# A change to a kernel

A Trainium2 kernel in raw Bass. Each change is traced through the code before it is run; then its result is given, and at the end why.

## The inputs

The reference program's inputs, by name, type and shape:

~~~text
x: float32 [4, 512, 512]
ctx_512: float32 [4, 512, 128]
L0_xattn_q_norm_w: float32 [512]
L0_xattn_k_norm_w: float32 [128]
L0_xattn_w_out: float32 [512, 512]
L0_ffn_W_router: float32 [512, 8]
L0_ffn_W_gate: float32 [512, 1376]
L0_ffn_W_up: float32 [512, 1376]
L0_ffn_W_down: float32 [1376, 512]
L0_ffn_sA_gate: float32 [512, 8]
L0_ffn_sB_gate: float32 [8, 1376]
L0_ffn_sA_up: float32 [512, 8]
L0_ffn_sB_up: float32 [8, 1376]
L0_ffn_sA_down: float32 [1376, 8]
L0_ffn_sB_down: float32 [8, 512]
L0_ffn_A_gate: float32 [8, 512, 8]
L0_ffn_B_gate: float32 [8, 8, 1376]
L0_ffn_A_up: float32 [8, 512, 8]
L0_ffn_B_up: float32 [8, 8, 1376]
L0_ffn_A_down: float32 [8, 1376, 8]
L0_ffn_B_down: float32 [8, 8, 512]
L0_ffn_expert_bias: float32 [8]
L1_xattn_W_k: float32 [128, 128]
L1_xattn_b_k: float32 [128]
L1_xattn_ln_gamma: float32 [512]
L1_xattn_ln_beta: float32 [512]
L1_ffn_router_w: float32 [64, 512]
L1_ffn_w_gate: float32 [64, 512, 192]
L1_ffn_w_up: float32 [64, 512, 192]
L1_ffn_w_down: float32 [64, 192, 512]
~~~

## The kernel

This version passes the check below. Parts that the changes do not touch are left out, as marked.

~~~python
import concourse.bass as bass
from concourse import mybir
F32 = mybir.dt.float32
F32R = mybir.dt.float32r
BF16 = mybir.dt.bfloat16
U32 = mybir.dt.uint32
ALU = mybir.AluOpType
ACT = mybir.ActivationFunctionType
AX = mybir.AxisListType.X
P = 128
B, T, C = 4, 512, 512
NT = T // P
KC = C // P
H, G = 16, 4
HPG = H // G
HD = C // H
CKV = G * HD
ROT = HD // 2
E0, R0 = 8, 8
LR = R0 * (E0 + 1)
DFF = 1376
NF = -(-DFF // P)
PJ = E0 + 2 * LR
WBG = KC * 2 * P
WBU, WD = WBG + P, WBG + 2 * P
WAD = WD + C
WCOLS = WAD + LR
E1, K1, F1, CAP = 64, 8, 192, 128
FH = F1 // 2
NTOK = B * T
ROWS = NTOK + P
HROW = C + E1
ABSENT = -3.0e38
EPS_LN, EPS_RMS, EPS_SIM = 1e-5, 1e-5, 1e-6
class Chain:
    def __init__(self, engine, sem, per, base=0):
        self.engine, self.sem, self.per, self.base, self.n = engine, sem, per, base, 0
    def __call__(self, instruction):
        self.n += 1
        instruction.then_inc(self.sem, 1)
        self.engine.wait_ge(self.sem, self.base + self.n)
    def post(self, instruction):
        self.n += 1
        instruction.then_inc(self.sem, 1)
        return self.n
    def need(self, n):
        self.engine.wait_ge(self.sem, self.base + n)
    def end(self):
        assert self.n == self.per, (self.sem, self.n, self.per)
def build(nc, x, ctx_in, w, out, hx):
    place = {"at": 16896}
    def sb(name, shape, dt=F32):
        size = 1
        for s in shape[1:]:
            size *= s
        size = -(-size * mybir.dt.size(dt) // 32) * 32
        t = nc.alloc_sbuf_tensor_at(name, shape, dt, offset=place["at"])
        place["at"] += size
        assert place["at"] <= 229344, (name, place["at"])
        return t
    def sem(name):
        return nc.alloc_semaphore(name)
    PS = nc.alloc_psum_tensor("PS", [P, 8 * 512], F32)
    def bank(i, a=0, b=512, parts=P):
        return PS[0:parts, i * 512 + a:i * 512 + b]
# ... lines 66 to 73 left out
    KEYS = [sb(f"KEYS{i}", [E1, CAP + T]) for i in range(2)]
    LST = sb("LST", [E1, CAP])
    next8 = sb("next8", [E1, 8])
    mhalf = sb("mhalf", [P, 8])
    IDX = sb("IDX", [P, E1], U32)
# ... lines 79 to 97 left out
    X = sb("X", [P, NT, C])
    XIN = sb("XIN", [P, NT, C])
    CTX = sb("CTX", [P, NT, CKV])
    KVT = sb("KVT", [P, T])
    KV = sb("KV", [P, NT, CKV])
    V8 = sb("V8", [P, NT, HPG * (P + HD)])
    ST6 = sb("ST6", [P, NT, 6])
    MV = sb("MV", [P, NT, 2])
    sm = [sb(f"sm{i}", [P, NT]) for i in range(6)]
    XN = sb("XN", [P, NT, C])
    QR = sb("QR", [P, NT, C])
    KR = sb("KR", [P, NT, CKV])
    FST6 = sb("FST6", [P, 2 * NT, 6])
    FMV = sb("FMV", [P, 2 * NT, 2])
    fvar, finv = sb("fvar", [P, 2 * NT]), sb("finv", [P, 2 * NT])
    fvar2, fscale, fms = sb("fvar2", [P, NT]), sb("fscale", [P, NT]), sb("fms", [P, NT])
    XW, QA, QB = XN[:, 0, :], XN[:, 1, :], XN[:, 2, :]
    FIRST_QAB = ((QA, QB), (X[:, 0, :], X[:, 1, :]))
    region = place["at"]
    OTH = sb("OTH", [P, KC, T], F32R)
    OTL = sb("OTL", [P, KC, T], F32R)
    Y = sb("Y", [P, NT, T])
    HN = sb("HN", [P, NT, HROW])
    KS = sb("KS", [P, NT, P])
    QS = [sb(f"QS{n}", [P, NT, P]) for n in range(HPG)]
    KST = sb("KST", [P, T], F32R)
    QST = [sb(f"QST{n}", [P, T], F32R) for n in range(HPG)]
    NM = sb("NM", [P, NT * HPG])
    NM2 = sb("NM2", [P, P])
    RM = sb("RM", [P, T], F32R)
    SUMS = sb("SUMS", [P, T])
    UN = sb("UN", [P, T])
    RD = sb("RD", [P, NT * HPG])
    RDB = sb("RDB", [P, NT * HPG, HD])
    PT = sb("PT", [P, 10, P * HPG])
    OT = sb("OT", [P, G, T])
    pt_at = [0, 4, 7, 9]
    def PTj(j):
        return PT[:, pt_at[j]:pt_at[j] + NT - j, :].rearrange("p a b -> p (a b)").rearrange(
            "p (n q) -> p n q", n=HPG)
    place["at"] = region
    XTH = sb("XTH", [P, KC, T], F32R)
    XTL = sb("XTL", [P, KC, T], F32R)
    WRAW = [sb(f"WRAW{s}", [P, WCOLS]) for s in range(2)]
    WHI = [sb(f"WHI{s}", [P, WCOLS], F32R) for s in range(2)]
    WLO = [sb(f"WLO{s}", [P, WCOLS], F32R) for s in range(2)]
    SIL = sb("SIL", [P, T])
    HID = sb("HID", [P, T])
    HH = [sb(f"HH{s}", [P, T], F32R) for s in range(2)]
    HL = [sb(f"HL{s}", [P, T], F32R) for s in range(2)]
    LG = sb("LG", [P, NT, 2, LR])
    LXH = sb("LXH", [LR, 2, T], F32R)
    LXL = sb("LXL", [LR, 2, T], F32R)
    LDH = sb("LDH", [LR, T], F32R)
    LDL = sb("LDL", [LR, T], F32R)
    r8 = [sb(f"r8_{i}", [P, NT, E0]) for i in range(4)]
    top2 = sb("top2", [P, NT, 8])
    WX = sb("WX", [P, NT, LR])
    WXT = sb("WXT", [LR, T])
    LD = sb("LD", [LR, T])
    place["at"] = region
    XTF = sb("XTF", [P, KC, T])
    OT1 = sb("OT1", [P, T])
    SC = sb("SC", [P, NT, E1])
    SR = sb("SR", [P, NT, E1])
    MK = sb("MK", [P, NT, E1])
# ... lines 164 to 178 left out
    ZR = sb("ZR", [P, HROW])
    assert place["at"] <= region + 2 * KC * T * 4 + (T + HROW) * NT * 4
    def cols(g, width, at=0, n=None):
        n = width if n is None else n
        return slice(g * width + at, g * width + at + n) if isinstance(g, int) else bass.ds(g * width + at, n)
    def span(e, n):
        return slice(e * n, (e + 1) * n) if isinstance(e, int) else bass.ds(e * n, n)
    def row(g):
        return slice(g, g + 1) if isinstance(g, int) else bass.ds(g, 1)
    def rows(ap, n):
        return ap.rearrange("(t p) c -> p t c", p=P)
    def bcast(ap, n):
        return ap.rearrange("(a n) -> a n", a=1).broadcast_to([P, n])
# ... lines 192 to 202 left out
    S = {n: sem(n) for n in names}
    w_loaded = [sem("w_loaded0"), sem("w_loaded1")]
    M = {n: sem("m_" + n) for n in ("idx xgt_ps xgt_sb gu_ps sil wc hm hmt_ps hmt_sb y_ps y_sb added".split())}
    scattered = sem("scattered")
    tables_loaded, setup_loaded, setup_dve, setup_act, tables_made = (sem(n) for n in (
        "tables_loaded", "setup_loaded", "setup_dve", "setup_act", "tables_made"))
    CONSTANTS = [(ident, w["ident"]), (identb, w["identb"]), (mask_qk, w["mask_qk"]), (mask_kq, w["mask_kq"]),
                 (dummy, w["dummy"]), (blockmask, w["blockmask"]), (sel_raw, w["sel"]), (wk, w["wk"]),
                 (rw, w["rw"]), (wo_raw, w["wo"]), (ac_raw, w["acat"]), (bd_raw, w["bdown"])]
    SETUP_LOADED = 16 * (len(CONSTANTS) + 4)
    DVE_B, DVE_G, POOL_G = KSTEPS["dve"], KSTEPS["g_dve"], KSTEPS["g_pool"]
    POOL_TABLES = 2
    def rotary_table(engine, kind, t):
        tab_c, tab_s, wt, c_, s_, nh = {"q": (cosw, sinw, wq_bc, cq, sq, H), "k": (cosk, sink, wkn_bc, ck, sk, G)}[kind]
        def heads(ap, a, b):
            return ap.rearrange("p (h d) -> p h d", h=nh)[:, :, a:b]
        def table(ap, a, b):
            return ap[:, t, a:b].unsqueeze(1).broadcast_to([P, nh, b - a])
        yield engine.tensor_tensor(heads(tab_c[:, t, :], 0, HD), heads(wt[:, :], 0, HD), table(c_, 0, HD), ALU.mult)
        yield engine.tensor_tensor(heads(tab_s[:, t, :], 0, ROT), heads(wt[:, :], ROT, HD), table(s_, 0, ROT), ALU.mult)
        yield engine.tensor_tensor(heads(tab_s[:, t, :], ROT, HD), heads(wt[:, :], 0, ROT), table(s_, ROT, HD), ALU.mult)
    def alone(engine, name):
        engine.sem_inc(S["alone_" + name], 1)
    def list_round(dve, n, c):
        step = Chain(dve, S["list_dve"], 6, n * 6)
        for h in range(2):
            src, dst = KEYS[h], KEYS[1 - h]
            alone(dve, "dve")
            step(dve.max(next8[:, :], src[:, :]))
            alone(dve, "dve")
            step(dve.match_replace(dst[:, :], next8[:, :], src[:, :], -1.0))
            step(dve.tensor_copy(LST[:, bass.ds(16 * c + 8 * h, 8)], next8[:, :]))
        step.end()
    MAX_UNITS = [(3, 0, 2, 0, 512), (3, 2, 2, 1024, 512), (2, 0, 2, 0, 512), (2, 2, 2, 1024, 512),
                 (1, 0, 4, 0, 256), (0, 0, 4, 1024, 128)]
    PROB_UNITS = [(0, n, 1) for n in range(HPG)] + [(1, n, 1) for n in range(HPG)] + [(2, 0, 2), (2, 2, 2), (3, 0, 4)]
    FIRST_STACKS = ((0, 4), (1, 6), (2, 7), (3, 4), (4, 6))
    ACT_STACKS, DVE_STACKS = 5 + 3 * (G - 1), 2 * (G - 1)
    MU, PU = len(MAX_UNITS), len(PROB_UNITS)
# ... lines 242 to 244 left out
            def load_batch(b):
                ctx_rows, x_rows = ((ap[b * T:(b + 1) * T, :] if isinstance(b, int) else ap[bass.ds(b * T, T), :])
                                    for ap in (ctx_in, x))
                sp.dma_start(CTX[:, :, :], rows(ctx_rows, NT)).then_inc(S["ctx_loaded"], 16)
                sp.dma_start(XIN[:, :, :], rows(x_rows, NT)).then_inc(S["x_loaded"], 16)
# ... lines 250 to 271 left out
                def load_w(f, slot):
                    sp.wait_ge(S["wg_hi"], 1 + b * NF + f - 1)
                    sp.wait_ge(S["wg_lo"], 1 + b * NF + f - 1)
                    sp.wait_ge(S["wd_hi"], 1 + b * NF + f - 1)
                    sp.wait_ge(S["wd_lo"], 1 + b * NF + f - 1)
                    alone(sp, "sp")
                    sp.dma_start(WRAW[slot][:, :], w["ffn"][bass.ds(f * P, P), :]).then_inc(w_loaded[slot], 16)
# ... lines 279 to 295 left out
            def front_power(fb, n):
                pool.wait_ge(S["f_in"], 1 + 2 * fb + n)
                if n == 1:
                    ins = pool.tensor_tensor(finv[:, :], fvar[:, :], mhalf[:, :], ALU.pow)
                else:
                    ins = pool.tensor_tensor(fms[:, :], fvar2[:, :], mhalf[:, 0:NT], ALU.pow)
                ins.then_inc(S["f_out"], 1)
            def front_q(fb, t, qab=(QA, QB)):
                pool.wait_ge(S["qab_ready"], 1 + NT * fb + t + 1)
                if not isinstance(t, int):
                    alone(pool, "pool")
                pool.tensor_tensor(QR[:, row(t), :], qab[0].unsqueeze(1), qab[1].unsqueeze(1), ALU.add).then_inc(S["q_ready"], 1)
# ... lines 308 to 324 left out
            def values(gi, g):
                pool.wait_ge(S["pv_ps"], 1 + gi)
                alone(pool, "pool")
                diagonal = V8[:, :, :].rearrange("p t (n c) -> p t n c", c=P + HD)[:, :, :, 0:HD]
                pool.tensor_copy(diagonal, CTX[:, :, cols(g, HD)].unsqueeze(2).broadcast_to(
                    [P, NT, HPG, HD])).then_inc(S["v_ready"], 1)
            def first_group(fb):
                pool.wait_ge(S["q_ready"], 1 + NT * (fb + 1))
                pool.wait_ge(S["k_ready"], 1 + fb + 1)
                stacks(fb * G, 0)
                values(fb * G, 0)
# ... lines 336 to 345 left out
                def power(n):
                    pool.wait_ge(S["norm_in"], 1 + 4 * b + n)
                    pool.tensor_tensor(sm[1][:, :], sm[0][:, :], mhalf[:, 0:NT], ALU.pow).then_inc(S["norm_out"], 1)
                def split_output(gi, g):
                    pool.wait_ge(S["o_ready"], 1 + gi + 1)
                    alone(pool, "pool")
                    pool.tensor_copy(OTH[:, row(g), :], OT[:, row(g), :]).then_inc(S["oT_hi"], 1)
                    pool.wait_ge(S["oT_hi"], 1 + (G - 1) * b + g + 1)
                    alone(pool, "pool")
                    pool.tensor_tensor(OTL[:, row(g), :], OT[:, row(g), :], OTH[:, row(g), :],
                                       ALU.subtract).then_inc(S["oT_lo"], 1)
# ... lines 357 to 366 left out
                def hidden(f, slot):
                    pool.wait_ge(S["hid_ready"], 1 + b * NF + f + 1)
                    pool.wait_ge(S["dn_ps"], 1 + b * NF + f - 1)
                    hid_split(slot)
                def hid_split(slot):
                    alone(pool, "pool")
                    pool.tensor_copy(HH[slot][:, :], HID[:, :]).then_inc(S["hh_ready"], 1)
                def hidden_tail(f, slot):
                    pool.wait_ge(S["hh_ready"], 1 + b * NF + f + 1)
                    pool.tensor_tensor(HL[slot][:, :], HID[:, :], HH[slot][:, :], ALU.subtract).then_inc(S["hl_ready"], 1)
# ... lines 377 to 381 left out
                def two_chunks(i):
                    for d in (1, 2):
                        hidden(2 * i + d, d % 2)
                        hidden_tail(2 * i + d, d % 2)
                        if d == 1 and isinstance(i, int):
                            front_power(b + 1, 2)
                    front_q(b + 1, i)
# ... lines 389 to 406 left out
            def first_group(fb):
                act.wait_ge(S["ctxT_ps"], 1 + fb + 1)
                act.activation(XN[:, 3, :], bank(5), ACT.Copy).then_inc(S["ctxT_sb"], 1)
                for item, bk in FIRST_STACKS:
                    if item == 3:
                        act.wait_ge(S["kvT_ps"], 1 + fb + 1)
                        act.activation(KVT[:, :], bank(5), ACT.Identity, bias=bk_col[:, 0:1]).then_inc(S["kv_act"], 1)
                    act.wait_ge(S["stack_T"], 1 + 5 * G * fb + item + 1)
                    act.activation(([KST] + QST)[item][:, :], bank(bk), ACT.Copy).then_inc(S["stack_sb_a"], 1)
                act.wait_ge(S["kv_ps"], 1 + fb + 1)
                act.activation(KV[:, :, :], bank(7).rearrange("p (t d) -> p t d", t=NT),
                               ACT.Copy).then_inc(S["kv_row"], 1)
            first_group(0)
            with act.Fori(0, B) as b:
                def stacks(gi):
                    for item, dst in ((0, KST), (1, QST[0]), (3, QST[2])):
                        act.wait_ge(S["stack_T"], 1 + 5 * gi + item + 1)
                        act.activation(dst[:, :], bank(item), ACT.Copy).then_inc(S["stack_sb_a"], 1)
                def probabilities(gi):
                    for u, (j, n0, nh) in enumerate(PROB_UNITS):
                        act.wait_ge(S["st_ps"], 1 + PU * gi + u + 1)
                        act.activation(PTj(j)[:, n0:n0 + nh, :], bank(4 + u % 2, 0, nh * (NT - j) * P).rearrange(
                            "p (n q) -> p n q", n=nh), ACT.Exp).then_inc(S["pt_ready"], 1)
                def unload(gi):
                    act.wait_ge(S["pv_ps"], 1 + gi + 1)
                    lo, hi = slice(0, P // 2), slice(P // 2, P)
                    act.wait_ge(S["sums_T"], 1 + gi)
                    act.activation(SUMS[lo, :], PS[hi, 6 * 512:7 * 512], ACT.Copy).then_inc(S["sums_sb"], 1)
                    act.activation(SUMS[hi, :], PS[lo, 7 * 512:8 * 512], ACT.Copy).then_inc(S["sums_sb"], 1)
                    act.wait_ge(S["o_ready"], 1 + gi)
                    act.activation(UN[lo, :], PS[lo, 6 * 512:7 * 512], ACT.Copy).then_inc(S["out_sb"], 1)
                    act.activation(UN[hi, :], PS[hi, 7 * 512:8 * 512], ACT.Copy).then_inc(S["out_sb"], 1)
# ... lines 439 to 452 left out
                def wg_hi(f, slot, loads):
                    act.wait_ge(w_loaded[slot], 16 * loads)
                    act.activation(WHI[slot][:, 0:WD], WRAW[slot][:, 0:WD], ACT.Copy).then_inc(S["wg_hi"], 1)
# ... lines 456 to 458 left out
                def wd_hi(slot):
                    act.activation(WHI[slot][:, WD:WCOLS], WRAW[slot][:, WD:WCOLS], ACT.Copy).then_inc(S["wd_hi"], 1)
                def silu(f):
                    act.wait_ge(S["gate_ps"], 1 + b * NF + f + 1)
                    act.wait_ge(S["hid_ready"], 1 + b * NF + f)
                    act.activation(SIL[:, :], bank(0), ACT.Silu).then_inc(S["sil_ready"], 1)
                def chunk(f, slot, next_loads):
                    if next_loads is not None:
                        act.wait_ge(S["up_ps"], 1 + b * NF + f)
                        wg_hi(f + 1, 1 - slot, next_loads)
                    if not (isinstance(f, int) and f < 2):
                        act.wait_ge(S["dn_ps"], 1 + b * NF + f - 1)
                    wd_hi(slot)
                    silu(f)
# ... lines 473 to 508 left out
            def sig(instruction, name, value):
                instruction.then_inc(S[name], 1)
                dve.wait_ge(S[name], 1 + value)
# ... lines 512 to 536 left out
            def front_scales(fb):
                dve.wait_ge(S["f_out"], 1 + 2 * fb + 1)
                fstep(dve.tensor_tensor(fscale[:, :], finv[:, NT:2 * NT], finv[:, NT:2 * NT], ALU.mult))
                fstep(dve.tensor_tensor(fscale[:, :], fscale[:, :], FMV[:, NT:2 * NT, 1], ALU.mult))
                sig(dve.tensor_scalar(fvar2[:, :], fscale[:, :], EPS_RMS, None, ALU.add), "f_in", 2 * fb + 2)
                dve.wait_ge(S["f_out"], 1 + 2 * fb + 2)
                fstep(dve.tensor_tensor(fscale[:, :], finv[:, NT:2 * NT], fms[:, :], ALU.mult))
            def rotary(xm, qa, qb, tab_c, tab_s, last):
                hv = lambda ap, a, z: ap.rearrange("p (h d) -> p h d", d=HD)[:, :, a:z]
                fstep(dve.tensor_tensor(qa, xm, tab_c, ALU.mult))
                fstep(dve.tensor_tensor(hv(qb, 0, ROT), hv(xm, ROT, HD), hv(tab_s, 0, ROT), ALU.mult))
                last(dve.tensor_tensor(hv(qb, ROT, HD), hv(xm, 0, ROT), hv(tab_s, ROT, HD), ALU.mult))
            def front_q(fb, t, qab=(QA, QB)):
                if isinstance(t, int):
                    xt, sc, mn, tc, ts = XIN[:, t, :], fscale[:, t:t + 1], FMV[:, NT + t, 0:1], cosw[:, t, :], sinw[:, t, :]
                else:
                    xt, sc, mn = (XIN[:, bass.ds(t, 1), :].rearrange("p t c -> p (t c)"), fscale[:, bass.ds(t, 1)],
                                  FMV[:, bass.ds(NT + t, 1), 0])
                    tc, ts = (tab[:, bass.ds(t, 1), :].rearrange("p t c -> p (t c)") for tab in (cosw, sinw))
                fstep(dve.tensor_scalar(XW, xt, mn, sc, ALU.subtract, ALU.mult))
                rotary(XW, *qab, tc, ts, lambda ins: sig(ins, "qab_ready", NT * fb + t + 1))
            def front_k(fb):
                flat = lambda ap: ap.rearrange("p t c -> p (t c)")
                fstep(dve.tensor_tensor(XW.rearrange("p (t c) -> p t c", t=NT), CTX[:, :, :],
                                        finv[:, 0:NT].unsqueeze(2).broadcast_to([P, NT, CKV]), ALU.mult))
                rotary(XW, QA, QB, flat(cosk[:, :, :]), flat(sink[:, :, :]), fstep)
                sig(dve.tensor_tensor(flat(KR[:, :, :]), QA, QB, ALU.add), "k_ready", fb + 1)
# ... lines 564 to 599 left out
                def inverse_root():
                    dve.wait_ge(S["norm_out"], 1 + 4 * b + norms[0])
                def stats(tile, make, name):
                    for t in range(NT + 1):
                        if t < NT:
                            make(t)
                        if t > 0:
                            dve.wait_ge(S[name], 1 + NT * b + t)
                            n = step.post(dve.bn_stats(ST6[:, t - 1, :], tile(t - 1)))
                    step.need(n)
                    alone(dve, "dve")
                    for t in range(NT):
                        n = step.post(dve.bn_aggr(MV[:, t, :], ST6[:, t, :]))
                    step.need(n)
                def variances(eps):
                    norms[0] += 1
                    sig(dve.tensor_scalar(sm[0][:, :], MV[:, :, 1], eps, None, ALU.add), "norm_in", 4 * b + norms[0])
                def layer_norm(make, name, dst, ready):
                    stats(lambda t: X[:, t, :], make, name)
                    variances(EPS_LN)
                    inverse_root()
                    for t in range(NT):
                        dve.tensor_scalar(dst[:, t, 0:C], X[:, t, :], MV[:, t, 0:1], sm[1][:, t:t + 1],
                                          ALU.subtract, ALU.mult).then_inc(S[ready], 1)
                    dve.wait_ge(S[ready], 1 + NT * (b + 1))
# ... lines 625 to 672 left out
                def x1(t):
                    dve.wait_ge(S["op_ps"], 1 + NT * b + t + 1)
                    dve.tensor_tensor(X[:, t, :], bank(2 + t), XIN[:, t, :], ALU.add).then_inc(S["x1_ready"], 1)
# ... lines 676 to 681 left out
                def w_rest(n, slot, a, z, hi, lo):
                    dve.wait_ge(S[hi], 1 + b * NF + n + 1)
                    sig(dve.tensor_tensor(WLO[slot][:, a:z], WRAW[slot][:, a:z], WHI[slot][:, a:z], ALU.subtract),
                        lo, b * NF + n + 1)
# ... lines 686 to 713 left out
                def chunk(f, slot, last=False, meanwhile=lambda: None):
                    if not last:
                        w_rest(f + 1, 1 - slot, 0, WD, "wg_hi", "wg_lo")
                    w_rest(f, slot, WD, WCOLS, "wd_hi", "wd_lo")
                    meanwhile()
                    dve.wait_ge(S["sil_ready"], 1 + b * NF + f + 1)
                    dve.wait_ge(S["up_ps"], 1 + b * NF + f + 1)
                    dve.wait_ge(S["hl_ready"], 1 + b * NF + f)
                    sig(dve.tensor_tensor(HID[:, :], SIL[:, :], bank(1), ALU.mult), "hid_ready", b * NF + f + 1)
# ... lines 723 to 730 left out
                def two_chunks(i):
                    for d in (1, 2):
                        chunk(2 * i + d, d % 2)
                        if d == 1 and isinstance(i, int):
                            front_scales(b + 1)
                        list_round(dve, (NF // 2 - 1) * 2 * b + 2 * i + d - 1, 2 * i + d - 1)
                        if d == 2:
                            fstep.base, fstep.n = (b + 1) * KSTEPS["f_dve"] + fdone + i * 3, 0
                            dve.wait_ge(S["q_ready"], 1 + NT * (b + 1) + i)
                            front_q(b + 1, i)
# ... lines 741 to 755 left out
                def x2(t):
                    dve.wait_ge(S["ffn_ps"], 1 + NT * b + t + 1)
                    dve.tensor_tensor(X[:, t, :], bank(4 + t), X[:, t, :], ALU.add).then_inc(S["x2_ready"], 1)
# ... lines 759 to 779 left out
                def x3(t):
                    if t == NT - 1:
                        dve.wait_ge(S["e_ready"], 1 + NT * (b + 1))
                        step(dve.reciprocal(sm[2][:, t:NT], ssum[:, t:NT]))
                    dve.scalar_tensor_tensor(out=X[:, t, :], in0=Y[:, t, :], scalar=sm[2][:, t:t + 1],
                                             in1=X[:, t, :], op0=ALU.mult, op1=ALU.add).then_inc(S["x3_ready"], 1)
# ... lines 786 to 819 left out
            def three(dst, a, b_, first, last, **kw):
                pe.matmul(dst, a[0], b_[0], start=first, stop=False, **kw)
                pe.matmul(dst, a[0], b_[1], start=False, stop=False, **kw)
                return pe.matmul(dst, a[1], b_[0], start=False, stop=last, **kw)
            def stack_T(gi, items):
                for item, bk in items:
                    pe.wait_ge(S["stack_ready"], 1 + 5 * gi + item + 1)
                    for t in range(NT):
                        mm = pe.transpose(bank(bk, t * P, (t + 1) * P), ([KS] + QS)[item][:, t, :], ident[:, :])
                    mm.then_inc(S["stack_T"], 1)
            def masks(at, nh, width, c, mask):
                per = min(nh, 512 // width)
                for n in range(0, nh, per):
                    blocks = PS[:, at + n * width:at + (n + per) * width].rearrange("p (n k) -> p n k", n=per)
                    pe.matmul(blocks[:, :, c:c + P], identb[:, :], mask[:, :].unsqueeze(1).broadcast_to(
                        [P, per, P]), start=True, stop=False, skip_group_check=True)
            def max_unit(gi, i):
                t, n0, nh, at, width = MAX_UNITS[i]
                n_keys = (t + 1) * P
                if i >= 2:
                    pe.wait_ge(S["s_max"], 1 + MU * gi + i - 1)
                masks(at, nh, width, t * P, mask_qk)
                for n in range(nh):
                    a = at + n * width
                    mm = pe.matmul(PS[:, a:a + n_keys], QST[n0 + n][:, t * P:(t + 1) * P], KST[:, 0:n_keys],
                                   start=False, stop=True, skip_group_check=True)
                mm.then_inc(S["s_ps"], 1)
# ... lines 847 to 903 left out
                def divisors(gi, part):
                    if part == "sums":
                        pe.wait_ge(S["sums_sb"], 1 + 2 * (gi + 1))
                        for t in range(NT):
                            mm = pe.transpose(bank(0, t * P, (t + 1) * P), SUMS[:, t * P:(t + 1) * P], ident[:, :])
                        mm.then_inc(S["sums_T"], 1)
                    else:
                        pe.wait_ge(S["sums_inv"], 1 + gi + 1)
                        for t in range(NT):
                            mm = pe.matmul(bank(1, t * P, (t + 1) * P), RDB[:, t * HPG:(t + 1) * HPG, :].rearrange(
                                "p n d -> p (n d)"), ident[:, :], start=True, stop=True)
                        mm.then_inc(S["inv_ps"], 1)
                def open_group(gi, before=None):
                    prob_unit(gi, 0, "scores")
                    prob_unit(gi, 1, "scores")
                    if before is not None:
                        divisors(before, "sums")
                    pe.wait_ge(S["rm_ready"], 1 + gi + 1)
                    prob_unit(gi, 0, "maxima")
                    prob_unit(gi, 1, "maxima")
                def group(gi, g, following):
                    prob_unit(gi, 2)
                    times_v(gi, 0)
                    prob_unit(gi, 3)
                    prob_unit(gi, 4)
                    times_v(gi, 1)
                    prob_unit(gi, 5)
                    prob_unit(gi, 6)
                    times_v(gi, 2)
                    if following:
                        pe.wait_ge(S["o_ready"], 1 + gi)
                    for u in (7, 8, 9, 10):
                        prob_unit(gi, u)
                        if following and u > 7:
                            stack_T(gi + 1, ((u - 8, u - 8),))
                    if following:
                        stack_T(gi + 1, ((3, 3),))
                    times_v(gi, 3)
                    if following:
                        pe.wait_ge(S["pt_ready"], 1 + PU * gi + 10)
                        stack_T(gi + 1, ((4, 5),))
                    times_v(gi, 4)
                    if following:
                        pe.wait_ge(S["stack_sb_a"], 1 + ACT_STACKS * b + 5 + 3 * (g + 1))
                        pe.wait_ge(S["stack_sb_d"], 1 + DVE_STACKS * b + 2 * (g + 1))
                        max_unit(gi + 1, 0)
                        max_unit(gi + 1, 1)
                        times_v(gi, 5)
                        max_unit(gi + 1, 2)
                        times_v(gi, 6)
                        max_unit(gi + 1, 3)
                        times_v(gi, 7)
                        max_unit(gi + 1, 4)
                        times_v(gi, 8)
                        max_unit(gi + 1, 5)
                        times_v(gi, 9, 10)
                        rows_of_maxima(gi + 1)
                        open_group(gi + 1, gi)
                        divisors(gi, "inverses")
                    else:
                        times_v(gi, 5, 6, 7, 8, 9, 10)
                        divisors(gi, "sums")
                def rows_of_maxima(gi):
                    pe.wait_ge(S["nm_ready"], 1 + gi + 1)
                    pe.transpose(bank(3, 0, P), NM2[:, :], ident[:, :]).then_inc(S["mt_ps"], 1)
                for i in range(2, MU):
                    max_unit(b * G, i)
                rows_of_maxima(b * G)
                open_group(b * G)
                alone(pe, "pe")
                with pe.Fori(0, G - 1) as g:
                    group(b * G + g, g, True)
                group(b * G + G - 1, G - 1, False)
                for k0, k1 in ((0, KC - 1), (KC - 1, KC)):
                    if k1 < KC:
                        pe.wait_ge(S["oT_lo"], 1 + (G - 1) * (b + 1))
                    else:
                        pe.wait_ge(S["oT_last_lo"], 1 + b + 1)
                    for t in range(NT):
                        if k1 < KC and t == 1:
                            divisors(b * G + G - 1, "inverses")
                        sl = slice(t * P, (t + 1) * P)
                        for k in range(k0, k1):
                            mm = three(bank(2 + t), (OTH[:, k, sl], OTL[:, k, sl]), (woH[:, k, :], woL[:, k, :]),
                                       k == 0, k == KC - 1)
                        if k1 == KC:
                            mm.then_inc(S["op_ps"], 1)
                for t in range(NT):
                    pe.wait_ge(S["xn_ready"], 1 + NT * b + t + 1)
                    for k in range(KC):
                        mm = pe.transpose(bank(4 + t, k * P, (k + 1) * P), XN[:, t, k * P:(k + 1) * P], ident[:, :])
                    mm.then_inc(S["xT_ps"], 1)
                for t in range(NT):
                    pe.wait_ge(S["xT_lo"], 1 + NT * b + t + 1)
                    sl = slice(t * P, (t + 1) * P)
                    for k in range(KC):
                        mm = three(bank(2 + t // 2, (t % 2) * 256, (t % 2) * 256 + PJ),
                                   (XTH[:, k, sl], XTL[:, k, sl]), (acH[:, k, :], acL[:, k, :]), k == 0, k == KC - 1)
                    if t % 2:
                        mm.then_inc(S["pj_ps"], 1)
                def gate_up(f, slot, parts="weights lora"):
                    hi, lo = WHI[slot], WLO[slot]
                    pe.wait_ge(S["wg_lo"], 1 + b * NF + f + 1)
                    for h, (bk, free, done) in enumerate(((0, "sil_ready", "gate_ps"), (1, "hid_ready", "up_ps"))):
                        if "weights" in parts:
                            pe.wait_ge(S[free], 1 + b * NF + f)
                            for k in range(KC):
                                c0 = k * 2 * P + h * P
                                three(bank(bk), (hi[:, c0:c0 + P], lo[:, c0:c0 + P]), (XTH[:, k, :], XTL[:, k, :]),
                                      k == 0, False)
                        if "lora" in parts:
                            c0 = WBG + h * P
                            three(bank(bk), (hi[0:LR, c0:c0 + P], lo[0:LR, c0:c0 + P]), (LXH[:, h, :], LXL[:, h, :]),
                                  False, True).then_inc(S[done], 1)
                def down(f, slot):
                    hi, lo = WHI[slot], WLO[slot]
                    pe.wait_ge(S["wd_lo"], 1 + b * NF + f + 1)
                    pe.wait_ge(S["hl_ready"], 1 + b * NF + f + 1)
                    three(bank(2, parts=LR), (hi[:, WAD:WAD + LR], lo[:, WAD:WAD + LR]),
                          (HH[slot][:, :], HL[slot][:, :]), False, False, skip_group_check=True)
                    for t in range(NT):
                        sl = slice(t * P, (t + 1) * P)
                        mm = three(bank(4 + t), (HH[slot][:, sl], HL[slot][:, sl]),
                                   (hi[:, WD:WD + C], lo[:, WD:WD + C]), False, False, skip_group_check=True)
                    mm.then_inc(S["dn_ps"], 1)
                gate_up(0, 0, "weights")
                pe.wait_ge(S["lg_ready"], 1 + b + 1)
                for h in range(2):
                    for t in range(NT):
                        mm = pe.transpose(bank(6 + h, t * P, (t + 1) * P, parts=LR), LG[:, t, h, :], ident[:, :])
                    mm.then_inc(S["lx_ps"], 1)
                for t in range(NT):
                    mm = pe.transpose(bank(3, t * P, (t + 1) * P, parts=LR), WX[:, t, :], ident[:, :])
                mm.then_inc(S["wxT_ps"], 1)
                pe.wait_ge(S["lx_lo"], 1 + 2 * (b + 1))
                gate_up(0, 0, "lora")
                for bk in (2, 4, 5, 6, 7):
                    pe.matmul(bank(bk), zrow[:, 0:P], zrow[:, :], start=True, stop=False, skip_group_check=True)
                alone(pe, "pe")
                with pe.Fori(0, NF // 2) as i:
                    for d in (1, 2):
                        gate_up(2 * i + d, d % 2)
                        down(2 * i + d - 1, (d + 1) % 2)
                slot = (NF - 1) % 2
                hi, lo = WHI[slot], WLO[slot]
                pe.wait_ge(S["wd_lo"], 1 + b * NF + NF)
                pe.wait_ge(S["hl_ready"], 1 + b * NF + NF)
                three(bank(2, parts=LR), (hi[:, WAD:WAD + LR], lo[:, WAD:WAD + LR]), (HH[slot][:, :], HL[slot][:, :]),
                      False, True, skip_group_check=True).then_inc(S["ha_ps"], 1)
                for t in range(NT):
                    sl = slice(t * P, (t + 1) * P)
                    mm = three(bank(4 + t), (HH[slot][:, sl], HL[slot][:, sl]),
                               (hi[:, WD:WD + C], lo[:, WD:WD + C]), False, False, skip_group_check=True)
                mm.then_inc(S["dn_ps"], 1)
                pe.wait_ge(S["ld_lo"], 1 + b + 1)
                for t in range(NT):
                    sl = slice(t * P, (t + 1) * P)
                    three(bank(4 + t), (LDH[:, sl], LDL[:, sl]), (bdH[:, :], bdL[:, :]), False, True,
                          skip_group_check=True).then_inc(S["ffn_ps"], 1)
                for t in range(NT):
                    pe.wait_ge(S["xn3_ready"], 1 + NT * b + t + 1)
                    for k in range(KC):
                        mm = pe.transpose(bank(t, k * P, (k + 1) * P), XN[:, t, k * P:(k + 1) * P], ident[:, :])
                    mm.then_inc(S["xT3_ps"], 1)
                pe.wait_ge(S["xT3_sb"], 1 + NT * (b + 1))
                for k in range(KC):
                    mm = pe.matmul(bank(4), KV[:, k, :], XTF[:, k, :], start=(k == 0), stop=(k == KC - 1))
                mm.then_inc(S["o1_ps"], 1)
                pe.wait_ge(S["o1_sb"], 1 + b + 1)
                for t in range(NT):
                    pe.matmul(bank(t), OT1[:, t * P:(t + 1) * P], KVT[:, :], start=True,
                              stop=True).then_inc(S["sim_ps"], 1)
                first_group(b + 1, 1 + b + 1)
                pe.wait_ge(S["stack_sb_a"], 1 + ACT_STACKS * (b + 1) + 5)
                pe.wait_ge(S["kv_act"], 1 + b + 2)
                pe.wait_ge(S["kv_row"], 1 + b + 2)
                for t in range(NT):
                    pe.wait_ge(S["xn4_ready"], 1 + NT * b + t + 1)
                    for k in range(KC):
                        mm = pe.transpose(bank(4 + t, k * P, (k + 1) * P), HN[:, t, k * P:(k + 1) * P], ident[:, :])
                    mm.then_inc(S["xT4_ps"], 1)
                for t in range(NT):
                    pe.wait_ge(S["xT4_sb"], 1 + NT * b + t + 1)
                    for k in range(KC):
                        mm = pe.matmul(bank(4, t * E1, (t + 1) * E1), XTF[:, k, t * P:(t + 1) * P], rw[:, k, :],
                                       start=(k == 0), stop=(k == KC - 1))
                mm.then_inc(S["lgt_ps"], 1)
                max_unit((b + 1) * G, 0)
                max_unit((b + 1) * G, 1)
                pe.wait_ge(S["mk_ready"], 1 + b + 1)
                alone(pe, "pe")
                for t in range(NT):
                    mm = pe.transpose(bank(5, t * P, (t + 1) * P, parts=E1), MK[:, t, :], ident[:, :])
                mm.then_inc(S["mk_ps"], 1)
    place["at"] = part3_base
    LT = sb("LT", [P, E1])
    lv = sb("lv", [P, E1])
    NW = NX = 12
    W1 = [sb(f"W1_{s}", [P, KC, 2 * F1]) for s in range(NW)]
    W2 = [sb(f"W2_{s}", [FH, 2, C]) for s in range(NW)]
    IDX1 = [sb(f"IDX1_{s}", [P, 1], U32) for s in range(NX)]
    XG = [sb(f"XG{s}", [P, HROW]) for s in range(NX)]
    XGT = [sb(f"XGT{s}", [P, KC, P]) for s in range(2)]
    WC = [sb(f"WC{s}", [P, 1]) for s in range(2)]
    SL = [sb(f"SL{s}", [P, F1]) for s in range(2)]
    HM = [sb(f"HM{s}", [P, F1]) for s in range(2)]
    HMT = [sb(f"HMT{s}", [FH, 2, P]) for s in range(2)]
    YE = [sb(f"YE{s}", [P, C]) for s in range(4)]
    lst_ready, lst_ps, idx_ready = sem("lst_ready"), sem("lst_ps"), sem("idx_ready")
    expert_loaded = [sem(f"expert_loaded{s}") for s in range(NW)]
    gathered = [sem(f"gathered{s}") for s in range(NX)]
    AHEAD = 4
    def experts(engine, body, start, stop):
        rounds = (stop - start) // NW
        def call(i, d):
            body((i * NW + start + d), (start + d) % NW, i + (start + d) // NW)
        with engine.Fori(0, rounds) as i:
            for d in range(NW):
                call(i, d)
        for e in range(start + rounds * NW, stop):
            body(e, e % NW, e // NW)
    with nc.Block() as block:
        @block.sync
        def _(sp):
            def load(e, s):
                sp.dma_start(W1[s][:, :, :], w["w1"][span(e, P), :].rearrange(
                    "p (k f) -> p k f", k=KC)).then_inc(expert_loaded[s], 16)
                sp.dma_start(W2[s][:, :, :], w["w2"][span(e, FH), :].rearrange(
                    "p (h c) -> p h c", h=2)).then_inc(expert_loaded[s], 16)
            for s in range(NW):
                load(s, s)
            def reload(e, s, r):
                sp.wait_ge(M["y_ps"], 1 + e + 1 - NW)
                alone(sp, "sp")
                sp.wait_ge(expert_loaded[s], 32 * r)
                alone(sp, "sp")
                load(e, s)
            experts(sp, reload, NW, E1)
        @block.gpsimd
        def _(pool):
            def gather(e, s):
                alone(pool, "pool")
                pool.tensor_copy(IDX1[s][:, :], IDX[:, bass.ds(e, 1)]).then_inc(M["idx"], 1)
                pool.wait_ge(M["idx"], 1 + e + 1)
                alone(pool, "pool")
                pool.indirect_dma_start(out=XG[s][:, :], out_offset=None, in_=hx,
                                        in_offset=bass.IndirectOffsetOnAxis(ap=IDX1[s][:, 0:1], axis=0),
                                        ).then_inc(gathered[s], 16)
            def scatter(e, s, first=False):
                if not first:
                    pool.wait_ge(scattered, 16 * e)
                    alone(pool, "pool")
                pool.sem_inc(M["added"], 1)
                pool.wait_ge(M["y_sb"], 1 + e + 1)
                alone(pool, "pool")
                pool.indirect_dma_start(out=out, out_offset=bass.IndirectOffsetOnAxis(ap=IDX1[s][:, 0:1], axis=0),
                                        in_=YE[s % 4][:, :], in_offset=None, compute_op=ALU.add,
                                        ).then_inc(scattered, 16)
            def expert(e, s, r):
                scatter(e, s)
                pool.wait_ge(M["hm"], 1 + e + AHEAD - NX + 1)
                gather(e + AHEAD, (s + AHEAD) % NX)
            pool.wait_ge(idx_ready, 1)
            for e in range(AHEAD):
                gather(e, e)
            for e in range(NX - AHEAD):
                scatter(e, e, first=(e == 0))
                gather(e + AHEAD, e + AHEAD)
            alone(pool, "pool")
            experts(pool, expert, NX - AHEAD, E1 - AHEAD)
            for e in range(E1 - AHEAD, E1):
                scatter(e, e % NX)
            pool.wait_ge(scattered, 16 * E1)
        @block.tensor
        def _(pe):
            def rows_T(e, s, r):
                pe.wait_ge(gathered[s], 16 * (r + 1))
                pe.wait_ge(M["xgt_sb"], 1 + e - 1 if not isinstance(e, int) or e > 1 else 1)
                for k in range(KC):
                    mm = pe.transpose(bank(s % 2, k * P, (k + 1) * P), XG[s][:, k * P:(k + 1) * P], ident[:, :])
                mm.then_inc(M["xgt_ps"], 1)
            def gate_up(e, s, r, between=lambda: None):
                pe.wait_ge(expert_loaded[s], 32 * (r + 1))
                pe.wait_ge(M["xgt_sb"], 1 + e + 1)
                pe.wait_ge(M["hm"], 1 + e - 1 if not isinstance(e, int) or e > 1 else 1)
                for k in range(KC):
                    if k == KC // 2:
                        between()
                    mm = pe.matmul(bank(2 + s % 2, 0, 2 * F1), XGT[s % 2][:, k, :], W1[s][:, k, :], start=(k == 0),
                                   stop=(k == KC - 1))
                mm.then_inc(M["gu_ps"], 1)
            def hidden_T(e, s):
                pe.wait_ge(M["hm"], 1 + e + 1)
                pe.wait_ge(M["hmt_sb"], 1 + e)
                for h in range(2):
                    mm = pe.transpose(bank(4 + s % 2, h * P, (h + 1) * P, parts=FH), HM[s % 2][:, h * FH:(h + 1) * FH],
                                      ident[:, :])
                mm.then_inc(M["hmt_ps"], 1)
            def down(e, s, r):
                pe.wait_ge(M["hmt_sb"], 1 + e + 1)
                pe.wait_ge(M["y_sb"], 1 + e)
                for h in range(2):
                    mm = pe.matmul(bank(6 + s % 2), HMT[s % 2][:, h, :], W2[s][:, h, :], start=(h == 0), stop=(h == 1))
                mm.then_inc(M["y_ps"], 1)
            pe.wait_ge(lst_ready, 2)
            pe.transpose(bank(0, 0, E1), LST[:, :], ident[0:E1, 0:E1]).then_inc(lst_ps, 1)
            pe.wait_ge(idx_ready, 1)
            rows_T(0, 0, 0)
            gate_up(0, 0, 0)
            rows_T(1, 1, 0)
            def expert(e, s, r):
                last = isinstance(e, int) and e == E1 - 1
                gate_up(e, s, r, lambda: hidden_T(e - 1, (s - 1) % NW))
                if not last:
                    rows_T(e + 1, (s + 1) % NW, r + (s + 1) // NW)
                down(e - 1, (s - 1) % NW, r if s else r - 1)
            experts(pe, expert, 1, E1)
            hidden_T(E1 - 1, (E1 - 1) % NW)
            down(E1 - 1, (E1 - 1) % NW, (E1 - 1) // NW)
        @block.scalar
        def _(act):
            def rows_T(e, u):
                act.wait_ge(M["xgt_ps"], 1 + e + 1)
                act.wait_ge(M["gu_ps"], 1 + e - 1 if not isinstance(e, int) or e > 1 else 1)
                act.activation(XGT[u][:, :, :], bank(u).rearrange("p (k q) -> p k q", k=KC),
                               ACT.Copy).then_inc(M["xgt_sb"], 1)
            def silu(e, u):
                act.wait_ge(M["gu_ps"], 1 + e + 1)
                act.wait_ge(M["hm"], 1 + e - 1 if not isinstance(e, int) or e > 1 else 1)
                act.activation(SL[u][:, :], bank(2 + u, 0, F1), ACT.Silu).then_inc(M["sil"], 1)
            def down(e, s):
                act.wait_ge(M["y_ps"], 1 + e + 1)
                if not isinstance(e, int) or e > 3:
                    act.wait_ge(M["added"], 1 + e - 3)
                act.activation(YE[s % 4][:, :], bank(6 + s % 2), ACT.Copy).then_inc(M["y_sb"], 1)
            rows_T(0, 0)
            silu(0, 0)
            rows_T(1, 1)
            def expert(e, s, r):
                silu(e, s % 2)
                if not (isinstance(e, int) and e == E1 - 1):
                    rows_T(e + 1, (s + 1) % 2)
                down(e - 1, (s - 1) % NW)
            for e in range(1, 5):
                expert(e, e, 0)
            experts(act, expert, 5, E1)
            down(E1 - 1, (E1 - 1) % NW)
        @block.vector
        def _(dve):
            dve.tensor_copy(KEYS[0][:, 0:CAP], LST[:, :]).then_inc(lst_ready, 1)
            dve.wait_ge(lst_ready, 1)
            done = 6 * B * (NF // 2 - 1) * 2
            step = Chain(dve, S["list_dve"], 2 * CAP // 8, done)
            for c in range(CAP // 8):
                src, dst, group = KEYS[c % 2], KEYS[1 - c % 2], LST[:, 8 * c:8 * c + 8]
                step(dve.max(group, src[:, :]))
                step(dve.match_replace(dst[:, :], group, src[:, :], -1.0))
            step.end()
            dve.memset(lv[:, :], 0.0).then_inc(lst_ready, 1)
            dve.wait_ge(lst_ps, 1)
            dve.wait_ge(lst_ready, 2)
            step = Chain(dve, S["list_dve"], 4, done + 2 * CAP // 8)
            lt = bank(0, 0, E1)
            step(dve.tensor_scalar(lv[:, :], lt, 0.0, None, ALU.is_gt))
            step(dve.tensor_scalar(LT[:, :], lt, -1.0, float(2 * NTOK), ALU.mult, ALU.add))
            step(dve.tensor_scalar(LT[:, :], LT[:, :], dummy[:, 0:1], None, ALU.subtract))
            step(dve.tensor_tensor(LT[:, :], LT[:, :], lv[:, :], ALU.mult))
            dve.tensor_scalar(IDX[:, :], LT[:, :], dummy[:, 0:1], None, ALU.add).then_inc(idx_ready, 1)
            def gated(e, s, r):
                u = s % 2
                dve.wait_ge(M["hm"], 1 + e - 1 if not isinstance(e, int) or e > 1 else 1)
                dve.tensor_copy(WC[u][:, :], XG[s][:, bass.ds(C + e, 1)]).then_inc(M["wc"], 1)
                dve.wait_ge(M["wc"], 1 + e + 1)
                dve.wait_ge(M["sil"], 1 + e + 1)
                dve.scalar_tensor_tensor(out=HM[u][:, :], in0=SL[u][:, :], scalar=WC[u][:, 0:1],
                                         in1=bank(2 + u, F1, 2 * F1), op0=ALU.mult,
                                         op1=ALU.mult).then_inc(M["hm"], 1)
            def hidden_T(e, u):
                dve.wait_ge(M["hmt_ps"], 1 + e + 1)
                dve.wait_ge(M["y_ps"], 1 + e - 1 if not isinstance(e, int) or e > 1 else 1)
                dve.tensor_copy(HMT[u][:, :, :], bank(4 + u, 0, 2 * P, parts=FH).rearrange(
                    "p (h q) -> p h q", h=2)).then_inc(M["hmt_sb"], 1)
            dve.wait_ge(gathered[0], 16)
            gated(0, 0, 0)
            def expert(e, s, r):
                hidden_T(e - 1, (s - 1) % 2)
                dve.wait_ge(gathered[s], 16 * (r + 1))
                gated(e, s, r)
            experts(dve, expert, 1, E1)
            hidden_T(E1 - 1, 1)
BY_DMA = {"x_loaded", "ctx_loaded", "hx_stored", "out_stored", "dve_step", "g_dve", "g_pool", "list_dve", "f_dve", "rev_loaded"}
KSTEPS = {"f_dve": 38, "dve": 81, "g_dve": 2, "g_pool": 5}
def shape_constants():
    import numpy as np
    p = np.arange(P)
    c = {}
    c["ident"] = np.eye(P, dtype=np.float32)
    bf = mybir.dt.np(BF16)
    c["identb"] = np.eye(P).astype(bf)
    later = p[None, :] > p[:, None]
    c["mask_qk"] = np.where(later, -1e30, 0.0).astype(bf)
    c["mask_kq"] = np.where(later.T, -1e30, 0.0).astype(bf)
    c["dummy"] = (NTOK + p).astype(np.float32)[:, None]
    c["revt"] = np.tile(2 * NTOK - np.arange(NTOK, dtype=np.float32), (E1, 1))
    r = p % 32
    live = (r < NT * HPG) & (p < 64)
    c["blockmask"] = ((r[:, None] // HPG == np.arange(NT)) & live[:, None]).astype(np.float32)[:, :, None] * np.ones(
        (1, 1, P), np.float32)
    c["sel"] = ((r[:, None] % HPG == np.arange(HPG)) & live[:, None]).astype(np.float32)[:, :, None] * np.ones(
        (1, 1, P), np.float32)
    inv = (np.float32(1.0) / np.float32(10000.0) ** (np.arange(0, HD, 2, dtype=np.float32) / np.float32(HD)))
    fr = np.outer(np.arange(T, dtype=np.float32), inv.astype(np.float32)).astype(np.float32)
    emb = np.concatenate([fr, fr], -1)
    cos, sin = np.cos(emb.astype(np.float64)), np.sin(emb.astype(np.float64))
    sin = sin * np.where(np.arange(HD) < ROT, -1.0, 1.0)
    tiled = lambda a: np.ascontiguousarray(a.astype(np.float32).reshape(NT, P, HD).transpose(1, 0, 2))
    scale = float(HD) ** -0.5
    c["cos_q"], c["sin_q"], c["cos_k"], c["sin_k"] = tiled(cos * scale), tiled(sin * scale), tiled(cos), tiled(sin)
    return c
def lay_out(i):
    import numpy as np
    a = {k: np.asarray(v) for k, v in i.items()}
    kp = lambda m: np.ascontiguousarray(m.reshape(KC, P, -1).transpose(1, 0, 2))
    o = {}
    o["wo"] = kp(a["L0_xattn_w_out"].T)
    ex = lambda m: m.transpose(1, 0, 2).reshape(m.shape[1], -1)
    o["acat"] = kp(np.concatenate([a["L0_ffn_W_router"], a["L0_ffn_sA_gate"], ex(a["L0_ffn_A_gate"]),
                                   a["L0_ffn_sA_up"], ex(a["L0_ffn_A_up"])], 1))
    rowsb = lambda s, m: np.concatenate([s, m.reshape(E0 * R0, -1)], 0)
    o["bdown"] = np.ascontiguousarray(rowsb(a["L0_ffn_sB_down"], a["L0_ffn_B_down"]))
    st = np.zeros((NF, P, WCOLS), np.float32)
    bg, bu = rowsb(a["L0_ffn_sB_gate"], a["L0_ffn_B_gate"]), rowsb(a["L0_ffn_sB_up"], a["L0_ffn_B_up"])
    ad = np.concatenate([a["L0_ffn_sA_down"], ex(a["L0_ffn_A_down"])], 1)
    for f in range(NF):
        f0, f1 = f * P, min((f + 1) * P, DFF)
        n = f1 - f0
        for h, m in enumerate((a["L0_ffn_W_gate"], a["L0_ffn_W_up"])):
            for k in range(KC):
                st[f, :, k * 2 * P + h * P:k * 2 * P + h * P + n] = m[k * P:(k + 1) * P, f0:f1]
        st[f, 0:n, WD:WD + C] = a["L0_ffn_W_down"][f0:f1]
        st[f, 0:LR, WBG:WBG + n] = bg[:, f0:f1]
        st[f, 0:LR, WBU:WBU + n] = bu[:, f0:f1]
        st[f, 0:n, WAD:WAD + LR] = ad[f0:f1]
    o["ffn"] = st.reshape(NF * P, WCOLS)
    o["wk"] = np.ascontiguousarray(a["L1_xattn_W_k"].T)
    o["rw"] = kp(a["L1_ffn_router_w"].T)
    o["bk"], o["gamma"], o["beta"] = a["L1_xattn_b_k"], a["L1_xattn_ln_gamma"], a["L1_xattn_ln_beta"]
    o["ebias"], o["wq"], o["wkn"] = a["L0_ffn_expert_bias"], a["L0_xattn_q_norm_w"], a["L0_xattn_k_norm_w"]
    gu = np.concatenate([a["L1_ffn_w_gate"], a["L1_ffn_w_up"]], 2)
    o["w1"] = np.ascontiguousarray(gu.reshape(E1, KC, P, 2 * F1).transpose(0, 2, 1, 3)).reshape(E1 * P, -1)
    o["w2"] = np.ascontiguousarray(a["L1_ffn_w_down"].reshape(E1, 2, FH, C).transpose(0, 2, 1, 3)).reshape(
        E1 * FH, -1)
    o["x"] = np.concatenate([a["x"].reshape(NTOK, C), np.zeros((T, C), np.float32)], 0)
    o["ctx"] = np.concatenate([a["ctx_512"].reshape(NTOK, CKV), np.zeros((T, CKV), np.float32)], 0)
    return o
def kernel(**inputs):
    import numpy as np
    import concourse.bacc as bacc
    from concourse.bass_utils import run_bass_kernel_spmd as run
    nc = bacc.Bacc("TRN2", target_bir_lowering=False, num_devices=1)
    arrays = {"in_" + k: np.ascontiguousarray(v) for k, v in {**lay_out(inputs), **shape_constants()}.items()}
    ap = {k[3:]: nc.dram_tensor(k, v.shape, mybir.dt.from_np(v.dtype), kind="ExternalInput").ap()
          for k, v in arrays.items()}
    out = nc.dram_tensor("out", (ROWS, C), F32, kind="ExternalOutput").ap()
    hx = nc.dram_tensor("hx", (ROWS, HROW), F32, kind="Internal").ap()
    build(nc, ap["x"], ap["ctx"], ap, out, hx)
    r = run(nc, [arrays], core_ids=[0])
    return r.results[0]["out"][0:NTOK].reshape(B, T, C)
~~~

## The check

Each version is built for the chip and then run in the instruction-level simulator with its race detector on. The run must end, and the outputs must be finite and agree with the reference within bounds. A version can fail by a data race, a semaphore race, a deadlock, NaN or inf, wrong values, a read of memory that it has not written, or a refusal by the build. The simulator fills memory that was never written with NaN and refuses most reads of bytes that still belong to an earlier tile. The race detector takes semaphore waits and drains, with what follows from them, as order. Queue order serves between TensorE's matmuls and transposes, except in the row-tile case below; on another engine it does not order a compute instruction's write after an earlier compute instruction's read, whatever the distance. It also counts as data races, when nothing orders them, two engines on one PSUM bank and 32-partition quadrant, reads included; two matmuls from different row tiles of one tiling mode into one bank and quadrant; and two Pool instructions in which different Q7 cores both read or both write the same 16 partitions, the cores being counted from each operand's start partition. A wait on an engine's compute instruction covers its earlier compute instructions. Most reads of SBUF or PSUM bytes last written under another tensor's name are refused, padding included.

## Change 1, to the kernel above

~~~diff
--- before.py
+++ after.py
@@ -1112,7 +1112,7 @@
     lst_ready, lst_ps, idx_ready = sem("lst_ready"), sem("lst_ps"), sem("idx_ready")
     expert_loaded = [sem(f"expert_loaded{s}") for s in range(NW)]
     gathered = [sem(f"gathered{s}") for s in range(NX)]
-    AHEAD = 4
+    AHEAD = 8
     def experts(engine, body, start, stop):
         rounds = (stop - start) // NW
         def call(i, d):
@@ -1160,15 +1160,15 @@
                                         in_=YE[s % 4][:, :], in_offset=None, compute_op=ALU.add,
                                         ).then_inc(scattered, 16)
             def expert(e, s, r):
-                scatter(e, s)
                 pool.wait_ge(M["hm"], 1 + e + AHEAD - NX + 1)
                 gather(e + AHEAD, (s + AHEAD) % NX)
+                scatter(e, s)
             pool.wait_ge(idx_ready, 1)
             for e in range(AHEAD):
                 gather(e, e)
             for e in range(NX - AHEAD):
+                gather(e + AHEAD, e + AHEAD)
                 scatter(e, e, first=(e == 0))
-                gather(e + AHEAD, e + AHEAD)
             alone(pool, "pool")
             experts(pool, expert, NX - AHEAD, E1 - AHEAD)
             for e in range(E1 - AHEAD, E1):
~~~

### Trace

1. Hunks in order.
 - `AHEAD = 4` becomes 8. It feeds the Pool loop bounds, the slot arithmetic on IDX1/XG (12 slots) and the wait on `M["hm"]`.
 - In `expert`, the `hm` wait and `gather(e + AHEAD, ...)` now come before `scatter(e, s)`. Touched: IDX1, XG, YE reads, `idx`, `gathered`, `scattered`, `added`.
 - In the prologue, `gather` now comes before `scatter` for each e of `range(NX - AHEAD)`, now 4 trips. No tile or shape changes, so no space sum is due.

2. Indices. The prologue gathers 0..7, then 8, scatter 0, 9, scatter 1, 10, scatter 2, 11, scatter 3. `experts(pool, expert, 4, 56)`: rounds = 52 // 12 = 4, covering e = 4..51, then integers 52..55. First trip: e=4, s=4, gather(12) into slot (4+8)%12 = 0. Middle: e=28, s=4, gather(36) into slot 0, and 36%12 = 0. Last: e=55, s=7, gather(63) into slot 3, and 63%12 = 3. The tail scatters 56..63. Each expert is gathered once and scattered once, so `idx` and `scattered` keep their totals, including the final `16 * E1`.

3. IDX1 reuse: can gather(e+8) overwrite slot (e-4)%12 while scatter(e-4) still uses its indices? Formerly the slot belonged to e-8 and the wait in scatter(e) came first. Now the latest wait belongs to scatter(e-1): `pool.wait_ge(scattered, 16 * e)`, with argument 16(e-1), covering scatters 0..e-2. At e=4, scatter(3) waited for 48, so scatters 0, 1 and 2 have landed, and slot 0 needs scatter 0. At e=55 scatters 0..53 have landed, and slot 3 needs 51. Each scatter is issued only after the full count of its predecessors, so another DMA's early engine increments cannot meet 16(e-1); the Trainium skill's DMA page warns of that when DMAs share a semaphore in flight. The margin is two scatters.

4. XG reuse: is slot (e-4)%12 free? The wait is 1+e+8-12+1 = e-2, the value after `hm` of expert e-4, with the +1 base every `hm` wait uses. At e=4 it is 2, meaning expert 0. In `gated`, the copy `XG[s][:, bass.ds(C + e, 1)]` precedes that `hm` and is waited for through `wc`. That `hm` also follows `sil`, hence `gu_ps`, hence `xgt_sb`, hence `xgt_ps`, so the PE transposes of the slot are done. The old gather's writes and its IDX1 read precede `gathered[s]`, which PE and DVE waited for. Nothing still touches the slot.

5. `gathered[s]` as a semaphore: could the new increments meet an older wait? PE and DVE wait for 16*(r+1) on the slot, and both waits have passed before `hm` of e-4, so each slot has one DMA in flight at a time.

6. Does moving scatter(e) after the `hm` wait close a cycle? ACT's `down(e)` needs `added` from `scatter`, so a late scatter can stall ACT. But Pool reaches the wait after scatter(e-1), which waited for `y_sb` of e-1, and that follows `hm` of e-1. So `hm` of e-4 is already reached and the wait never blocks. The first trip: scatter(3) needed `y_sb` of 3, while the wait needs expert 0.

7. Prologue: does scatter(0) still progress? PE runs gate_up(1), rows_T(2), down(0), needing gathers 0..2, which are all issued. Gathers 8..11 use fresh slots 8..11 and wait only on `idx`. No cycle appears.

8. YE: `down(e)` overwrites YE[e%4] on `added`, whose preset is in lines left out. The order inside `scatter` (wait on `scattered`, then `sem_inc`, then `y_sb`) is unchanged, and inserting gathers between scatters removes no order. Closed for this diff.

9. Early first writes: slots 4..8 are now gathered straight after `idx_ready`, and formerly after scatter(0) began. Could a former tenant be live? The W1 slots of the same region are loaded at block start, and slots 0..3 were already gathered at this point; hx must be complete for gather(0). Each gather writes 128 full rows of HROW. Where part3_base lies is left out.

10. Pool neighbours: gather's `tensor_copy` then waits on `idx` before its DMA; scatter's wait follows gather's DMA. gather(8)'s copy follows gather(7)'s and writes a different tensor. The `alone` calls keep their places and total. Nine gathers may queue: about 9 descriptors per engine each, about 81, small against the ring in the 16 KiB scratch.

11. Weighing: no fault was found. The riskiest access is the IDX1 overwrite in gather(e+8), ordered by scatter(e-1)'s `pool.wait_ge(scattered, 16 * e)`; XG is ordered by the `hm` wait. The forecast is a pass.

Verdict before the run: it passes the check (chance of passing: 92 in 100).

### Result

The version failed with a data race.

~~~text
RaceCondition: Single-core race (core 0)
WRITE(YE0_3417) without proper synchronization with prior op READ(YE0_3417) that updates scattered to 16, but this WRITE only waited on scattered >= 0. The prior op is SDMA packets on SWDGE queue 0 (qPoolDynamic) engines 0,1,2,3,4,5,6,7,8,9,10,11,12,13,14,15 (#9 on engine 0).
Prior Instruction I-3816 :  PL DMACopy out=[dt.float32@out_set:[[512, 2176], [1, 512]]] in=[dt.float32@YE0_3417_set:[[512, 128], [1, 512]], dt.uint32@IDX1_0_3383_set:[[1, 128], [1, 1]], R[Pool_last_index_3814]] queue=qPoolDynamic mode=Copy oob_is_err=True cce_op=AluOpType.add single_packet=False ant_dge_precooked=False  update:S[scattered]+=16
Current Instruction I-4771 : ACT Activation wait:S[m_added]>=R[Activation_tmp_4768] out=[dt.float32@YE0_3417_set:[[512, 128], [1, 512]]] in=[dt.float32@PS_set+3072:[[4096, 128], [1, 512]], 0, 1, 0] func=ActivationFunctionType.Copy  update:S[m_y_sb]++1
~~~

## Trying a fix

The message sets ACT's write of YE0 against the first scatter's read, which takes `scattered` to 16; the write's wait on `m_added` carries only `scattered >= 0`. In `down(4)`, `1 + e - 3` is 2. With a preset of 1 (likely; its line is left out), scatter(0)'s `sem_inc` gives 2 before scatter(0) is issued. Scatter(1)'s increment gives 3, after its wait for 16. Formerly gather(5) followed scatter(1), and `gathered[5]` reached ACT through `gu_ps` in silu(5), just before down(4). The change issues gather(5) before any scatter, so that cover is gone. Step 8 missed it. The repair can make down(e) wait for scatter(e-3)'s increment, which follows scatter(e-4)'s completion. Mending the ACT wait keeps the gathers early. No other printed wait uses `added`.

~~~diff
--- before.py
+++ after.py
@@ -1235,5 +1235,5 @@
                 act.wait_ge(M["y_ps"], 1 + e + 1)
                 if not isinstance(e, int) or e > 3:
-                    act.wait_ge(M["added"], 1 + e - 3)
+                    act.wait_ge(M["added"], 1 + e - 2)
                 act.activation(YE[s % 4][:, :], bank(6 + s % 2), ACT.Copy).then_inc(M["y_sb"], 1)
             rows_T(0, 0)
~~~

Down(4) now waits for 3, reached after scatter(1) has waited for `scattered` 16, so YE0 is free; each later e shifts alike. The new risk is a deadlock. Scatter(e-3) increments `added` before its own `y_sb` wait and needs only scatter(e-4) landed and older `hm` values, so no cycle appears. Down(63) asks for 62, within the total. IDX1 and XG keep their waits. A different preset or a hidden second fault is the remaining doubt. Chance of passing: 91 in 100.

The patched version passed the check.

The run confirms that `1 + e - 2` orders ACT's write after the scatter's read; the patched version was not run on a chip. The patch cures the fault and keeps AHEAD 8 and the early gathers. It stops ACT from overwriting `YE` before its last reader ends; since it waits for the increment of scatter(e-3), Pool must also have issued the gather before that scatter. The preset of 1 rests on a left-out line. Waiting in `down` directly for `scattered` at `16 * (e - 3)` is another place to mend, untested.

## Why change 1 failed

The Trainium skill's DMA page gives only the full completion count as proof that a DMA is done. An increment posted before a DMA is issued therefore proves nothing about its read.

Before the change the gathers' place protected `YE`, and not only through `silu`. ACT also runs `rows_T(e + 2)` before `down(e)`. With AHEAD 4, `gather(e + 2)` followed `scatter(e - 2)`, which had waited for scatters up to e-3.

A chip is exposed too: ACT may overwrite rows not yet read; how often was not measured.

The trace in hindsight. Step 8 went wrong: "inserting gathers between scatters removes no order". It checked only the unchanged order inside `scatter` and set the preset of `added` aside as left out, although step 4 had already used the +1 base for `hm`. It also never counted which scatter releases `down(4)`, nor asked what the gather's place had been ordering for ACT.

The printed code shows where to look: ACT's `expert(5)` calls `silu(5)`, `rows_T(6)`, `down(4)`, and PE's `rows_T` waits on `gathered[s]`. Step 2 had listed gathers 0 to 8 ahead of scatter 0. That is enough to ask whether any wait on `scattered` still precedes `down(4)`. Step 11 ranked only IDX1 and XG and so left YE out. The arithmetic of steps 3 and 4 holds.

To carry over. When a prefetch distance grows or a prefetch moves ahead of a stage, check each other ring that the old placement ordered indirectly. For each reused buffer, count whether its own release signal is posted after the last reader's completion or merely before its issue.
